# A change to a kernel

A Trainium2 kernel in raw Bass. Each change is traced through the code before it is run; then its result is given, and at the end why.

## The inputs

The reference program's inputs, by name, type and shape:

~~~text
x: float32 [6250, 256]
src: int32 [200000]
dst: int32 [200000]
edge_attr_3: float32 [200000, 3]
L0_gnn_W: float32 [256, 256]
L0_gnn_a_src: float32 [8, 32]
L0_gnn_a_dst: float32 [8, 32]
L0_gnn_edge_W: float32 [256, 3]
L0_gnn_edge_b: float32 [256]
L0_gnn_bias: float32 [256]
L0_ffn_Wr: float32 [256, 8]
L0_ffn_br: float32 [8]
L0_ffn_W1: float32 [8, 256, 512]
L0_ffn_b1: float32 [8, 512]
L0_ffn_W2: float32 [8, 512, 256]
L0_ffn_b2: float32 [8, 256]
L0_ffn_gamma: float32 [256]
L0_ffn_beta: float32 [256]
~~~

## The kernel

This version passes the check below. Parts that the changes do not touch are left out, as marked.

~~~python
from contextlib import ExitStack
import concourse.bass as bass
from concourse import mybir
F32, BF16, I32, U32 = mybir.dt.float32, mybir.dt.bfloat16, mybir.dt.int32, mybir.dt.uint32
ALU, ACT, AX = mybir.AluOpType, mybir.ActivationFunctionType, mybir.AxisListType
P = 128
N, E = 6250, 200000
D, H, HD = 256, 8, 32
EF = 3
FF, NX, TOPK = 512, 8, 2
LN_EPS = 1e-5
CAPACITY = float(-(-N * 5 // (4 * NX)))
BIG = 1e30
ALL_ONES = -1
TILES = -(-N // P)
NT = TILES + TILES % 2
LASTROWS = N - (TILES - 1) * P
NODE_RING = 4
X_PIECES = 4
W = 4
SLOTS = P * W
Q = 16 // W
PAIRS = W // 2
EPP = -(-E // P)
PADS = P * EPP - E
ROWS_MAX = N + E // W + -(-PADS // W)
BLOCKS = -(-ROWS_MAX // P) // Q * Q + (Q if (-(-ROWS_MAX // P)) % Q else 0)
STEPS = BLOCKS // Q
GROUPS = -(-BLOCKS // P)
UNIT = 256
HALVES = SLOTS // UNIT
SUBS = 3
SUB = EPP // SUBS
assert SUB * SUBS == EPP and SLOTS == HALVES * UNIT and W == 2 * PAIRS
ROW = D + H
TABROW = D + 2 * H
DUMMY = TILES * P
SCRATCH = DUMMY
REC = 2 + EF + 1
# ... lines 40 to 42 left out
PLANES = 1 + EF
NOWHERE = float(1 << 23)
KA = 3 * EF
KE = 3 * (KA + 1)
ITEMS = 2 * BLOCKS
ITILES = -(-ITEMS // P)
# ... lines 49 to 56 left out
def merge_moments(nc, dve, stats, halves, moments, made, rows=(0, NT), before=0):
# ... lines 58 to 69 left out
class Scope(ExitStack):
# ... lines 71 to 73 left out
    def sb(self, name, shape, dt=F32):
        return self.enter_context(self.nc.sbuf_tensor(name, shape, dt))
    def ps(self, name, shape, dt=F32):
        return self.enter_context(self.nc.psum_tensor(name, shape, dt))
    def sem(self, name):
        return self.enter_context(self.nc.semaphore(name))
def store_table(nc, scr, b0, n, flags, places, stored):
    block = bass.ds(b0, n) if not isinstance(b0, int) else slice(b0, b0 + n)
    nc.sync.dma_start(scr["block_flags"][block, :, :], flags[0:n, :].unsqueeze(1).broadcast_to([n, H, P])).then_inc(stored, 16)
    nc.sync.dma_start(scr["block_places"][block, :], places[0:n, :]).then_inc(stored, 16)
def store_attrs(nc, scr, b0, n, parts, stored):
    block = bass.ds(b0, n) if not isinstance(b0, int) else slice(b0, b0 + n)
    nc.sync.dma_start(scr["block_attr"].rearrange("c (b s) -> b c s", s=SLOTS)[block, :, :], parts[0:n, :, :]).then_inc(stored, 16)
class Chain:
    def __init__(self, engine, sem, first=0):
        self.engine, self.sem, self.first, self.n = engine, sem, first, 0
# ... lines 90 to 92 left out
    def wait(self):
        if self.n:
            self.engine.wait_ge(self.sem, self.first + self.n)
def by_unit(v):
    return v.rearrange("p (u s) -> p u s", u=HALVES)
def move_words(nc, x, j, held, to, moved):
# ... lines 99 to 101 left out
    x.wait()
    x.link(nc.vector.scalar_tensor_tensor(to, moved, ALL_ONES, held, ALU.bitwise_xor, ALU.bitwise_and))
    x.wait()
# ... lines 105 to 112 left out
def make_rows_of(nc, x, words, base, base_mod, t, ro, flags, item, last_ok, apart, row_id):
    x.wait()
# ... lines 115 to 117 left out
    near, ok, place, new = t["near"][:, :], t["ok"][:, :], t["place"][:, :], t["new"][:, :]
    x.link(nc.vector.scalar_tensor_tensor(apart, words.rearrange("p (r k) -> p k r", k=W), float(1 << VALID_AT),
                                          row_id.unsqueeze(1).broadcast_to([P, W, P]), ALU.is_lt, ALU.mult))
    x.wait()
# ... lines 122 to 124 left out
    x.wait()
    x.link(nc.vector.tensor_scalar(near, near, base_mod, None, ALU.subtract))
    x.wait()
    x.link(nc.vector.tensor_scalar(near, near, P - 1, None, ALU.bitwise_and))
    x.wait()
    x.link(nc.vector.scalar_tensor_tensor(place, near, 1.0, ok, ALU.add, ALU.mult))
    x.wait()
# ... lines 132 to 135 left out
    x.wait()
# ... lines 137 to 139 left out
def round_attrs(nc, x, i, attrs, parts):
    x.wait()
    x.link(nc.vector.tensor_copy(part_of(parts, i), attrs))
def leave_attrs(nc, x, i, attrs, parts):
    x.wait()
    x.link(nc.vector.tensor_tensor(attrs, attrs, part_of(parts, i), ALU.subtract))
def prologue(nc, a, scr, keep):
    with Scope(nc) as m:
        x_all = keep["x1"]
        ids_in = m.sb("ids_in", [P, 2, EPP + 1], I32)
# ... lines 150 to 156 stand in the diff
        prefix = m.sb("prefix", [P, 1])
        corner = m.sb("corner", [P, SUBS, P])
        unit_at = m.sb("unit_at", [P, GROUPS, HALVES])
# ... lines 160 to 162 left out
        sub_i = m.sb("sub_i", [P, GROUPS * HALVES], I32)
# ... lines 164 to 172 left out
        ro = keep["ro"]
# ... lines 174 to 184 left out
        xn = m.sb("xn", [P, 2, D])
        xnT = m.sb("xnT", [P, 2, 2, P])
        w_nat = m.sb("w_nat", [P, 2, D])
        w_ext = m.sb("w_ext", [P, 2, TABROW])
# ... lines 189 to 200 stand in the diff
        npos, t1, t2, slot = (work[:, i, :] for i in range(4))
        compared = work[:, 1, :].bitcast(BF16)[:, 0:GROUPS * HALVES * SUBS * P]
        way, keeps, far_way = work[:, 0, 0:SLOTS], work[:, 0, SLOTS:2 * SLOTS].bitcast(I32), work[:, 0, 2 * SLOTS:3 * SLOTS].bitcast(I32)
        turned, moved = (work[:, 1, i * SLOTS:(i + 1) * SLOTS].bitcast(I32) for i in range(2))
        small = {n: work[:, 1, 2 * SLOTS + i * P:2 * SLOTS + (i + 1) * P] for i, n in enumerate(("near", "ok", "place", "new"))}
        small["near"] = small["near"].bitcast(I32)
        planes = work[:, 2:4, :].rearrange("p i e -> p (i e)")[:, 0:PLANES * SLOTS].rearrange("p (f s) -> p f s", f=PLANES)
        parts = ids_in[:, :, :].rearrange("p i e -> p (i e)").bitcast(BF16)[:, 0:KA * SLOTS].rearrange("p (f s) -> p f s", f=KA)
        subs = attr[:, 0:GROUPS * HALVES * SUB].rearrange("p (c e) -> p c e", c=GROUPS * HALVES)
        words = rec[:, :, :].rearrange("p e w -> p (e w)")
        run = SLOTS * REC
        in_words = EPP * REC // run
        assert in_words + 1 == GROUPS and run <= EPP * EF
        runs = [(words[:, g * run:(g + 1) * run] if g < in_words else attr[:, 0:run]).rearrange("p (e w) -> p e w", w=REC) for g in range(GROUPS)]
        rec_i = rec[:, :, :].bitcast(I32)
        assert 3 * SLOTS <= EPP and PLANES * SLOTS <= 2 * EPP and 4 * P <= SLOTS and KA * SLOTS <= 4 * EPP and GROUPS * HALVES * SUBS * P <= 2 * EPP and GROUPS * HALVES * SUB <= EPP * EF
        names = """pads dst_loaded src_loaded attr_loaded w_loaded zeros_made consts_made ident_made table last_up
# ... lines 218 to 224 stand in the diff
        s_runs = [keep["pool_dma"][f"runs{i}"] for i in range(GROUPS)]
        s_stored = [m.sem(f"s_node_stored{i}") for i in range(NODE_RING)]
        s_x = [m.sem(f"s_x_loaded{i}") for i in range(X_PIECES)]
# ... lines 228 to 234 stand in the diff
                step(t, t, 0)
            turns = last_step // NODE_RING
            with engine.Fori(0, turns - 1) as i:
                for u in range(NODE_RING):
                    step(i * NODE_RING + NODE_RING + u, u, i + 1)
            for t in range(turns * NODE_RING, last_step):
                step(t, t % NODE_RING, t // NODE_RING)
# ... lines 242 to 244 left out
        def _(sp):
            most, whole, rest = (P - 1) // 16 * 16, P - 1, EPP - PADS
# ... lines 247 to 251 left out
            sp.dma_start(dst_i[0:1, 1:EPP + 1], ids[0:EPP].rearrange("(p e) -> p e", p=1)).then_inc(s["dst_loaded"], 16)
            sp.dma_start(dst_i[whole:P, 0:rest + 1], ids[whole * EPP - 1:E].rearrange("(p e) -> p e", p=1)).then_inc(s["dst_loaded"], 16)
            for p0, p1 in ((0, most), (most, whole)):
                sp.dma_start(src_i[p0:p1, :], a["src"][p0 * EPP:p1 * EPP].rearrange("(p e) -> p e", e=EPP)).then_inc(s["src_loaded"], 16)
            sp.dma_start(src_i[whole:P, 0:rest], a["src"][whole * EPP:E].rearrange("(p e) -> p e", p=1)).then_inc(s["src_loaded"], 16)
            for p0, p1 in ((0, most), (most, whole)):
                sp.dma_start(attr[p0:p1, :], flat[p0 * EPP * EF:p1 * EPP * EF].rearrange("(p e) -> p e", p=p1 - p0)).then_inc(s["attr_loaded"], 16)
            sp.dma_start(attr[whole:P, 0:rest * EF], flat[whole * EPP * EF:E * EF].rearrange("(p e) -> p e", p=1)).then_inc(s["attr_loaded"], 16)
# ... lines 260 to 264 left out
            sp.dma_start(keep["item_row"][:, 0:D], a["gnn_bias"].partition_broadcast(P)).then_inc(s["bias_loaded"], 16)
            sp.wait_ge(s["table"], SLOT_AT)
            sp.dma_start(scr["slots"].rearrange("(p s) e -> p (s e)", s=SUBS), slot).then_inc(s["slots_stored"], 16)
            sp.wait_ge(s["rec_pad_made"], 1)
            sp.dma_start(scr["records"][P * EPP:P * EPP + UNIT, :].rearrange("(p e) w -> p (e w)", p=P), rec_pad[:, :]).then_inc(s["rec_stored"], 16)
            sp.wait_ge(s["attr_copied"], 1)
            sp.wait_ge(s["rec_filled"], 3)
            sp.dma_start(scr["records"][0:P * EPP, :].rearrange("(p e) w -> p (e w)", p=P), words).then_inc(s["rec_stored"], 16)
            sp.wait_ge(s["dummy_made"], 4)
            sp.dma_start(scr["sums"][OUTSCR:SUM_ROWS, :].rearrange("(t p) n -> p t n", p=P),
                         zero[:, :].unsqueeze(1).broadcast_to([P, ITILES, ROW])).then_inc(s["dummy_stored"], 16)
            sp.dma_start(scr["rows"][DUMMY:DUMMY + P, :], dummy[:, :]).then_inc(s["dummy_stored"], 16)
            def store(t, b):
                sp.wait_ge(s["rows_made"], t + 1)
                to = block_of(scr["rows"].rearrange("(t p) n -> t p n", p=P), t)
                sp.dma_start(to[:, :], out_rows[:, b, :]).then_inc(s_stored[b], 16)
            node_loop(nc.sync, lambda: None, lambda t, b, turn: store(t, b), NT - 1)
            sp.wait_ge(s["rows_out"], 1)
# ... lines 283 to 291 left out
        def _(pool):
# ... lines 293 to 313 left out
            nc.gpsimd.iota(keep["even_i"][:, :], pattern=[[0, 1]], base=1, channel_multiplier=1).then_inc(s["merge_consts"], 1)
            nc.gpsimd.iota(keep["lane_i"][:, :], pattern=[[0, 1]], base=0, channel_multiplier=1).then_inc(s["merge_consts"], 1)
            nc.gpsimd.iota(keep["own"][:, :], pattern=[[P, ITILES]], base=OUTSCR, channel_multiplier=1,
                           allow_small_or_imprecise_dtypes=True).then_inc(s["merge_consts"], 1)
            nc.gpsimd.iota(keep["tile_at"][:, :], pattern=[[1, NT]], base=0, channel_multiplier=0,
                           allow_small_or_imprecise_dtypes=True).then_inc(s["merge_consts"], 1)
            nc.gpsimd.iota(keep["node_id"][:, :], pattern=[[Q * P, NT]], base=0, channel_multiplier=Q,
                           allow_small_or_imprecise_dtypes=True).then_inc(s["merge_consts"], 1)
            nc.gpsimd.iota(keep["after_p"][:, :], pattern=[[0, 1]], base=1, channel_multiplier=1,
                           allow_small_or_imprecise_dtypes=True).then_inc(s["merge_consts"], 1)
            nc.gpsimd.memset(keep["before"][:, :], 1.0).then_inc(s["merge_consts"], 1)
            nc.gpsimd.memset(keep["later"][:, :], 1.0).then_inc(s["merge_consts"], 1)
            pool.wait_ge(s["merge_consts"], 8)
            nc.gpsimd.affine_select(out=keep["before"][:, :], in_=keep["before"][:, :], compare_op=ALU.is_gt, fill=0.0, base=0,
                                    pattern=[[1, NT]], channel_multiplier=-1).then_inc(s["merge_consts"], 1)
            nc.gpsimd.affine_select(out=keep["later"][:, :], in_=keep["later"][:, :], compare_op=ALU.is_gt, fill=0.0, base=0,
                                    pattern=[[1, ITILES]], channel_multiplier=-1).then_inc(s["merge_consts"], 1)
# ... lines 331 to 334 left out
            pool.dma_start(enc_f[KA:KA + 1, :], a["edge_b"].rearrange("(o n) -> o n", o=1)).then_inc(s["enc_loaded"], 16)
# ... lines 336 to 338 left out
            for c in range(GROUPS * HALVES):
                pool.indirect_dma_start(subs[:, c, :], None, scr["slots"],
                                        bass.IndirectOffsetOnAxis(ap=sub_i[:, c:c + 1], axis=0)).then_inc(s_subs, 16)
# ... lines 342 to 347 left out
            for j in range(3):
                pool.dma_start(keep["expander"][KA * j:KA * (j + 1), :], enc_p[0:KA, j, :]).then_inc(s["enc_moved"], 16)
                pool.dma_start(keep["expander"][3 * KA + j:3 * KA + j + 1, :], enc_p[KA:KA + 1, j, :]).then_inc(s["enc_moved"], 16)
# ... lines 351 to 354 left out
            for g in range(GROUPS):
                pool.wait_ge(s_runs[g], 16 * HALVES)
                to = planes[:, 1:, :] if g == 0 else keep["planes"][:, g - 1, 1:, :]
# ... lines 358 to 363 stand in the diff
            pe.wait_ge(s["ident_made"], 2)
            for i in range(2):
                for o in range(2):
                    last = nc.tensor.transpose(p_w[:, (2 * i + o) * P:(2 * i + o + 1) * P],
                                               w_nat[:, o, i * P:(i + 1) * P], keep["ident"][:, :])
# ... lines 369 to 375 left out
            for n, (col, made) in enumerate(((t1, FIRST_LAST_AT), (t1, ROW_LAST_AT))):
                pe.wait_ge(s["table"], made)
                nc.tensor.transpose(p_last, col[:, EPP - 1:EPP], keep["ident"][:, :]).then_inc(s["last_up"], 1)
                pe.wait_ge(s["table"], made + 1)
                nc.tensor.transpose(p_carry, carry_row[0:1, n, 0:P], keep["ident"][0:1, 0:1]).then_inc(s["last_down"], 1)
# ... lines 381 to 384 left out
            def transpose_tile(t, b):
                pe.wait_ge(s["xn_made"], t + 1)
                if not early(t, 2):
                    pe.wait_ge(s["xT_moved"], t - 1)
                for i in range(2):
                    last = nc.tensor.transpose(p_xT[b][:, i, :], xn[:, b, i * P:(i + 1) * P], keep["ident"][:, :])
                last.then_inc(s["xT_made"], 1)
            def project_tile(t, b):
                pe.wait_ge(s["xT_moved"], t + 1)
                if not early(t, 2):
                    pe.wait_ge(s["rows_made"], t - 1)
                for i in range(2):
                    last = nc.tensor.matmul(p_h[b][:, :], xnT[:, b, i, :], w_ext[:, i, :], start=(i == 0), stop=(i == 1))
# ... lines 398 to 401 left out
                project_tile(0, 0)
            def step(t, b, turn):
                transpose_tile(t + 2, b % 2)
# ... lines 405 to 410 stand in the diff
            last.then_inc(s["base_up"], 1)
        @block.scalar
        def _(act):
# ... lines 414 to 419 left out
            nc.scalar.copy(rec[:, :, 2:2 + EF], attr[:, :].rearrange("p (e f) -> p e f", f=EF)).then_inc(s["attr_copied"], 1)
            act.wait_ge(s["dst_loaded"], 64)
            nc.scalar.copy(rec[:, :, 2 + EF], dst_i[:, 1:EPP + 1]).then_inc(s["rec_filled"], 1)
            act.wait_ge(s["table"], SLOT_AT)
            nc.scalar.copy(rec[:, :, 0], slot).then_inc(s["rec_filled"], 1)
# ... lines 425 to 439 left out
            def move_transposed(t, b):
# ... lines 441 to 443 left out
                nc.scalar.copy(xnT[:, b, :, :], p_xT[b][:, :, :]).then_inc(s["xT_moved"], 1)
            def make_rows(t, b, stored):
                act.wait_ge(s["h_made"], t + 1)
                if not early(t, NODE_RING):
                    act.wait_ge(s_stored[b], stored * 16)
                nc.scalar.copy(out_rows[:, b, :], p_h[b % 2][:, :]).then_inc(s["rows_made"], 1)
# ... lines 450 to 467 left out
        def _(dve):
# ... lines 469 to 520 left out
                nc.vector.tensor_scalar(corner[:, i, :], keep["ident"][:, :], slot[:, i * SUB:i * SUB + 1], None, ALU.mult).then_inc(s["corner_made"], 1)
# ... lines 522 to 568 left out
            def make_words(x, g, to):
                far = float(g * P * SLOTS)
                dve.wait_ge(s_runs[g], 16 * HALVES)
                x.wait()
                x.link(nc.vector.scalar_tensor_tensor(way, runs[g][:, :, 0], far, slot_at[:, :, :].rearrange("p u s -> p (u s)"),
                                                      ALU.subtract, ALU.subtract))
                x.wait()
                nc.vector.tensor_scalar(keeps, way, float(UNIT - 1), float(ALL_ONES), ALU.is_le, ALU.mult)
                x.link(nc.vector.tensor_scalar(far_way, way, float(UNIT - 1), float(UNIT), ALU.min, ALU.add))
                x.wait()
                x.link(nc.vector.scalar_tensor_tensor(to, far_way, WAY_AT, runs[g].bitcast(I32)[:, :, 1], ALU.logical_shift_left, ALU.bitwise_or))
                x.wait()
                x.link(nc.vector.tensor_tensor(to, to, keeps, ALU.bitwise_and))
# ... lines 582 to 599 left out
            dve.wait_ge(s["attrs_out"], 1)
            for j in reversed(range(WAY_BITS)):
                move_words(nc, x, j, held, to, moved[:, :])
                move_attrs(nc, x, j, planes[:, 1:, :], moved[:, :])
                held, to = to, held
                if j == WAY_BITS - 2:
                    find_bases()
            make_rows_of(nc, x, held, base[:, 0:1], base_mod[:, 0:1], small, ro, flags, keep["item"][:, 0, 1:2], keep["last_ok"][:, 0:1],
# ... lines 608 to 622 stand in the diff
            dve.wait_ge(s["base_moved"], 1)
FIRST_LAST_AT, ROW_LAST_AT, SLOT_AT = 3, 11, 15
RING = 2
# ... lines 626 to 644 left out
    return Step(k).of(k // RING, k % RING)
def edge_loop(nc, a, scr, keep):
    with Scope(nc) as m:
# ... lines 648 to 663 stand in the diff
        below = m.sb("below", [P, Q, W, H])
        weighted = m.sb("weighted", [P, Q, W, ROW])
        sums = m.sb("sums", [P, RING, Q, ROW])
# ... lines 667 to 672 left out
        item_i = m.sb("item_i", [P, GROUPS, 2], I32)
        last_new = m.sb("last_new", [P, GROUPS])
        lane = m.sb("lane", [P, 1])
        sum_row_at = m.sb("sum_row_at", [P, GROUPS])
# ... lines 677 to 687 stand in the diff
        p_pick = m.ps("p_pick", [P, 512])
        p_turn = m.ps("p_turn", [P, 512])
        p_sum = [m.ps(f"p_sum{i}", [P, 512]) for i in range(2)]
        p_near = p_pick[:, 0:TABROW]
        p_rowT, p_back = p_turn[0:Q * H, 0:P], p_turn[:, 2 * P:2 * P + Q * H]
        p_weight = p_turn[:, 3 * P:3 * P + Q * W * H].rearrange("p (q k h) -> p q k h", q=Q, k=W)
        assert Q * W * H <= P
# ... lines 695 to 720 left out
        p_chain = [one[:, :, :].rearrange("p j n -> p (j n)")[:, 0:ROW] for one in p_enc[2:4]]
        p_gain, p_past, p_at = p_pick[:, 0:GROUPS], p_pick[0:NT, P:2 * P + 1], p_pick[:, 3 * P:3 * P + NT]
        last_n = ITEMS - (ITILES - 1) * P
        item_rows = lambda t: P if t < ITILES - 1 else last_n
        blocks_in = lambda g: min(P, BLOCKS - g * P)
        s_attr = [m.sem(f"s_attr_loaded{i}") for i in range(RING)]
# ... lines 727 to 742 stand in the diff
        turn = P // Q
        rest = STEPS - RING - 2 - (GROUPS - 1) * turn
        assert rest > 2 and turn % RING == 0
        def base_of(engine, q, b):
            col = keep["base_i"][0:1, q.s * Q + b:q.s * Q + b + 1] if isinstance(q.s, int) else keep["base_i"][0:1, bass.ds(q.s * Q + b, 1)]
            return engine.value_load(col, min_val=0, max_val=SCRATCH)
        @block.sync
        def _(sp):
            def load_attr(q):
# ... lines 752 to 755 left out
                for j in range(3):
                    sp.dma_start(attrT[KA * j:KA * (j + 1), q.par, :, :].rearrange("c q e -> c (q e)"), v).then_inc(s_attr[q.par], 16)
            def load_flags(q):
                if q.since(RING):
                    sp.wait_ge(s["tops"], q.prev().s)
                rows = scr["block_flags"].rearrange("(n q) h r -> n (q h) r", q=Q)
                sp.dma_start(flags[:, q.par, 0:P], block_of(rows, q.s)).then_inc(s_flags[q.par], 16)
            def load_places(q):
                if q.since(RING):
                    sp.wait_ge(s["picked"], Q * q.prev().s)
                rows = scr["block_places"].rearrange("(n q) r -> n (q r)", q=Q)
                v = rows[q.s:q.s + 1, :] if isinstance(q.s, int) else rows[bass.ds(q.s, 1), :]
                sp.dma_start(hotT[:, q.par, :, :].rearrange("p q r -> p (q r)"), v.broadcast_to([P, Q * P])).then_inc(s_places[q.par], 16)
            def load_windows(q):
                for b in range(Q):
# ... lines 771 to 773 left out
                    sp.dma_start(win[:, q.par, b, :], scr["rows"][bass.ds(node, P), :]).then_inc(s_win[q.par], 16)
            def store(q):
                sp.wait_ge(s["sums"], Q * q.s + Q)
                rows = scr["sums"][0:BLOCKS * P, :].rearrange("(n p q) e -> n p (q e)", q=Q, p=P)
                sp.dma_start(rows[q.s, :, :], sums[:, q.par, :, :].rearrange("p q e -> p (q e)")).then_inc(s_stored[q.par], 16)
# ... lines 779 to 783 left out
            def body(q):
# ... lines 785 to 787 left out
            def store_group(i, n):
                b0 = i * P + P
                sp.wait_ge(s["rows_out"], i + 1)
# ... lines 791 to 797 left out
            def items_in():
# ... lines 799 to 801 left out
                sp.dma_start(keep["item_row"][:, 0:ITEMS], flat_items[0:ITEMS].partition_broadcast(P)).then_inc(keep["items_loaded"], 16)
# ... lines 803 to 805 left out
            def last():
                store(straight(STEPS - 3))
                sp.wait_ge(s["tops_kept"], STEPS)
# ... lines 809 to 813 left out
                rows = scr["sums"][0:BLOCKS * P, :].rearrange("(n p q) e -> n p (q e)", q=Q, p=P)
                for b0, b1 in ((0, Q - 1), (Q - 1, Q)):
                    sp.wait_ge(s["sums"], Q * q.s + b1)
                    sp.dma_start(rows[q.s, :, b0 * ROW:b1 * ROW], sums[:, q.par, b0:b1, :].rearrange("p q e -> p (q e)")).then_inc(s["last_stored"], 16)
                for one in s_stored:
                    sp.wait_ge(one, 16 * (STEPS // RING - (1 if one is s_stored[q.par] else 0)))
# ... lines 820 to 841 left out
            for k in range(RING + (GROUPS - 1) * turn, STEPS - 2):
                body(straight(k))
# ... lines 844 to 847 left out
            last()
        @block.gpsimd
        def _(pool):
# ... lines 851 to 857 stand in the diff
                    if q.since(RING):
                        pool.wait_ge(s["weighted"], Q * q.prev().prev().s + b + 1)
                        nc.gpsimd.sem_inc(s["waited_by_pool"], 1)
                    if b or q.since(1):
                        pool.wait_ge(s["near"], Q * q.s + b)
                        nc.gpsimd.sem_inc(s["waited_by_pool"], 1)
                    for k in range(W):
                        pool.indirect_dma_start(src[:, q.par, b, k, :], None, scr["rows"],
                                                bass.IndirectOffsetOnAxis(ap=row_src[:, group % 2, k, at_block:at_block + 1], axis=0)
                                                ).then_inc(s_src[q.par][b], 16)
            def last():
# ... lines 869 to 873 left out
                for one in s_stored:
                    pool.wait_ge(one, 16 * early_steps // RING)
                for t in range(ITILES - 1):
                    pool.indirect_dma_start(keep["parts"][:, t, :], None, scr["sums"][0:early_steps * Q * P, :],
                                            bass.IndirectOffsetOnAxis(ap=keep["item_of"][:, t:t + 1], axis=0)).then_inc(parts_in, 16)
                q = straight(STEPS - 1)
                for one in s_stored:
                    pool.wait_ge(one, 16 * (STEPS // RING - (1 if one is s_stored[q.par] else 0)))
                pool.wait_ge(s["last_stored"], 32)
                t = ITILES - 1
                pool.indirect_dma_start(item_parts[0:last_n, t, :], None, scr["sums"],
                                        bass.IndirectOffsetOnAxis(ap=keep["item_of"][0:last_n, t:t + 1], axis=0)).then_inc(last_part_in, 16)
# ... lines 886 to 888 left out
                for t in range(ITILES):
                    n = item_rows(t)
                    pool.wait_ge(s["whole"], t + 1)
                    pool.indirect_dma_start(scr["sums"], bass.IndirectOffsetOnAxis(ap=keep["to"][0:n, t:t + 1], axis=0),
# ... lines 893 to 899 stand in the diff
                n = q.s * Q + b
                some = b or q.since(1)
                if b == 0:
# ... lines 903 to 911 left out
                if some:
                    pe.wait_ge(s["near"], n)
# ... lines 914 to 917 left out
            def turn_rows(q):
                if q.since(1):
                    pe.wait_ge(s["below"], q.s)
                nc.tensor.transpose(p_rowT, row_top[:, :, :].rearrange("p q h -> p (q h)"), keep["ident"][:, :]).then_inc(s["rowT"], 1)
            def turn_back(q):
                pe.wait_ge(s["tops"], q.s + 1)
                nc.tensor.sem_inc(s["waited_by_pe"], 1)
                nc.tensor.transpose(p_back, tops[:, q.par, :], keep["ident"][0:Q * H, 0:Q * H]).then_inc(s["back"], 1)
            def add_up(q, b):
# ... lines 927 to 931 left out
                if b > 1 or q.since(1):
                    pe.wait_ge(s["sums"], n - 1)
                for k in range(W):
# ... lines 935 to 944 stand in the diff
                group, u = divmod(q.s - RING, turn)
                pe.wait_ge(s["row_top"], q.s + 1)
                if 0 <= group < GROUPS - 1 and 0 <= u - TURNED_AT <= W:
                    turn_table(group + 1, u - TURNED_AT)
# ... lines 949 to 964 left out
            def count_blocks():
                pe.wait_ge(s["merge"], MERGE_READY)
                pe.wait_ge(s["near"], Q * STEPS)
# ... lines 968 to 976 left out
            def merge_items():
                pe.wait_ge(s["scale"], 1)
                for t in range(ITILES):
                    n = item_rows(t)
                    nc.tensor.transpose(p_scales[0:n, t, :], scale[:, t * P:t * P + n], keep["ident"][0:H, 0:H]).then_inc(s["scaled_up"], 1)
# ... lines 982 to 986 left out
                for t in range(ITILES):
# ... lines 988 to 998 left out
                        nc.tensor.matmul(p_past[:, P:P + 1], keep["before"][:, :], past[:, P - 1:P], start=True, stop=True).then_inc(s["carry"], 1)
                    if t == 4:
                        pe.wait_ge(s["at_made"], 1)
                        nc.tensor.transpose(p_at, sum_row, keep["ident"][0:NT, 0:NT]).then_inc(s["at_up"], 1)
            def last():
                body(straight(STEPS - 2), 1)
                count_blocks()
                q = straight(STEPS - 1)
# ... lines 1007 to 1009 left out
                add_up(q.prev(), 3)
                turn_back(q)
# ... lines 1012 to 1019 stand in the diff
            steps(body, last)
        @block.scalar
        def _(act):
# ... lines 1023 to 1030 stand in the diff
                act.wait_ge(s["apart"], n + 1)
                if q.since(RING):
                    act.wait_ge(s["summed"], Q * q.prev().prev().s + b + 1)
                nc.scalar.activation(hot[:, q.par, b, :], apart[:, :], ACT.Relu, scale=-1.0, bias=1.0).then_inc(s["hot"], 1)
# ... lines 1035 to 1040 left out
            def move_near(q, b):
                n = q.s * Q + b
                act.wait_ge(s["picked"], n + 1)
                if q.since(RING):
                    before = q.prev()
                    act.wait_ge(s["full"], before.s)
                    act.wait_ge(s["prod"], PAIRS * (Q * (before.s - 1) + b + 1))
                nc.scalar.copy(near[:, q.par, b, :], p_near).then_inc(s["near"], 1)
            def weights(q):
# ... lines 1050 to 1054 left out
                nc.scalar.activation(weighted[:, :, :, D:ROW].rearrange("p q k h -> p (q k) h"), of, ACT.Exp).then_inc(s["own_weight"], 1)
# ... lines 1056 to 1059 left out
            def move_sums(q, b):
                n = q.s * Q + b
                act.wait_ge(s["summed"], n + 1)
                if q.since(RING):
                    act.wait_ge(s_stored[q.par], 16 * q.turn)
                nc.scalar.copy(sums[:, q.par, b, :], p_sum[b % 2][:, 0:ROW]).then_inc(s["sums"], 1)
            def body(q, ahead=2):
# ... lines 1067 to 1107 left out
        def _(dve):
# ... lines 1109 to 1121 left out
            def scores(q):
# ... lines 1123 to 1126 left out
                nc.vector.tensor_tensor(flat(raw[:, :, :, :]), flat(dots[:, q.par, :, :, :]), flat(src[:, q.par, :, :, D:ROW]), ALU.add).then_inc(s["raw"], 1)
# ... lines 1128 to 1131 left out
                one = lambda v: v[:, :, :, :].rearrange("p q k h -> p (q k h)")
                nc.vector.scalar_tensor_tensor(one(score), one(full), 0.2, one(full), ALU.mult, ALU.max).then_inc(s["score"], 1)
# ... lines 1134 to 1160 left out
            def body(q, ahead=True):
# ... lines 1162 to 1203 left out
                nc.vector.tensor_tensor(own_end[:, :], last_node, keep["ident"][0:ITILES - 1, 0:ITILES - 1], ALU.mult).then_inc(s["merge"], 1)
# ... lines 1205 to 1212 left out
            def merge_together():
                for t in range(ITILES):
                    rows = P if t < ITILES - 1 else ITEMS - t * P
# ... lines 1216 to 1253 left out
            def scale_part(t):
# ... lines 1255 to 1257 left out
                nc.vector.tensor_tensor(item_parts[0:n, t, D:ROW], item_parts[0:n, t, D:ROW], scales[0:n, t, :], ALU.mult).then_inc(s["made"], 1)
            def scale_parts():
# ... lines 1260 to 1273 left out
                nc.vector.tensor_tensor_scan(past, sum_row, keep["before"][:, 0:1].broadcast_to([NT, P]), 0.0, ALU.add, ALU.add).then_inc(s["past"], 1)
                dve.wait_ge(s["carry"], 1)
                nc.vector.tensor_scalar(sum_row, past, p_past[:, P:P + 1], None, ALU.add).then_inc(s["at_made"], 1)
                dve.wait_ge(s["at_up"], 1)
# ... lines 1278 to 1284 stand in the diff
                attrs, words = keep["planes"][:, i, 1:PLANES, :], keep["planes"][:, i, 0, :].bitcast(I32)
                group = lambda v: v[:, i + 1:i + 2]
                if k == 0:
# ... lines 1288 to 1294 left out
                elif k == 2 * WAY_BITS:
# ... lines 1296 to 1299 left out
                    x.wait()
                    nc.vector.memset(last_new[:, 0:1], 0.0).then_inc(s["rows_out"], 1)
                elif k <= 2 * WAY_BITS + 5:
                    part, left = divmod(k - 2 * WAY_BITS - 1, 2)
                    (leave_attrs if left else round_attrs)(nc, x, part, attrs, parts)
                    if part == 2:
                        x.wait()
# ... lines 1307 to 1310 left out
            def add_bias(t):
                nc.vector.tensor_tensor(keep["x1"][:, t, :], keep["x1"][:, t, :], keep["item_row"][:, 0:D], ALU.add).then_inc(s["biased"], 1)
            y = Chain(dve, s["item"])
            def begin_items():
# ... lines 1315 to 1317 left out
                y.wait()
                y.link(nc.vector.tensor_copy(lane[:, :], keep["lane_i"][:, :]))
                y.wait()
                y.link(nc.vector.scalar_tensor_tensor(sum_row_at[:, :], lane[:, 0:1].broadcast_to([P, GROUPS]), 1.0 - P, keep["row_at"][:, :],
                                                      ALU.mult, ALU.add))
                y.wait()
                nc.vector.tensor_copy(item_i[:, :, 0], sum_row_at[:, :]).then_inc(s["items_made"], 1)
            def make_items():
                y.wait()
                y.link(nc.vector.tensor_tensor(last_new[:, :], item[:, :, 1], item[:, :, 0], ALU.not_equal))
                y.link(nc.vector.tensor_tensor(item_to[:, :], item[:, :, 1], item[:, :, 0], ALU.subtract))
                y.wait()
                y.link(nc.vector.tensor_tensor(last_new[:, :], last_new[:, :], last_ok[:, :], ALU.mult))
                y.wait()
                y.link(nc.vector.tensor_tensor(item_to[:, :], item_to[:, :], last_new[:, :], ALU.mult))
                y.link(nc.vector.tensor_tensor(item[:, :, 1], item[:, :, 1], keep["block_f"][:, :], ALU.add))
                y.wait()
                y.link(nc.vector.scalar_tensor_tensor(item_to[:, :], item_to[:, :], float(Q), sum_row_at[:, :], ALU.mult, ALU.add))
                y.link(nc.vector.tensor_tensor(item[:, :, 1], item[:, :, 1], last_ok[:, :], ALU.mult))
                y.wait()
# ... lines 1338 to 1350 left out
                place_gains()
                scale_parts()
            nc.vector.memset(flags[:, :, :], 0.0).then_inc(s["zeros_set"], 1)
# ... lines 1354 to 1361 stand in the diff
                body(straight(k))
            for i in range(GROUPS - 1):
                for u in range(turn):
                    body(straight(RING + i * turn + u))
# ... lines 1366 to 1368 left out
            for k in range(RING + (GROUPS - 1) * turn, STEPS - 2):
# ... lines 1370 to 1388 left out
def epilogue(nc, a, scr, keep, out):
# ... lines 1390 to 1396 left out
    with Scope(nc) as m:
# ... lines 1398 to 1440 left out
        block = m.enter_context(nc.Block())
# ... lines 1442 to 1465 left out
        def _(pool):
# ... lines 1467 to 1472 left out
            for g, (t0, t1) in enumerate(firsts):
                for t in range(t0, min(t1, TILES)):
                    rows = P if t < TILES - 1 else LASTROWS
# ... lines 1476 to 1489 left out
        def _(pe):
            def turn(t, b):
                rows = P if t < TILES - 1 else LASTROWS
# ... lines 1493 to 1496 left out
                    last = nc.tensor.transpose(p_turned[b][:, i, :], moe[:, t, i * P:(i + 1) * P], keep["ident"][:, :])
# ... lines 1498 to 1506 left out
                last = nc.tensor.transpose(p_up[1][:, i:i + 1], mean_row[0:1, i * P:(i + 1) * P], keep["ident"][0:1, 0:1])
# ... lines 1508 to 1751 left out
def build(nc, a, out):
    def dram(name, shape, dt=F32):
        return nc.dram_tensor("t_" + name, shape, dt, kind="Internal").ap()
    scr = dict(rows=dram("node_rows", (NT * P, TABROW)), slots=dram("edge_slots", (P * SUBS, SUB)),
               records=dram("edge_records", (P * EPP + UNIT, REC)), block_flags=dram("block_flags", (GROUPS * P, H, P)), block_places=dram("block_places", (GROUPS * P, P)), block_attr=dram("block_attr", (KA, GROUPS * P * SLOTS), BF16),
               items=dram("items", (GROUPS * P, 2)), item_of=dram("item_of", (GROUPS * P, 2), I32), sums=dram("block_sums", (SUM_ROWS, ROW)))
    with Scope(nc) as m:
        pool_dma = {n: m.sem("s_pool_" + n) for n in ("enc_loaded", "enc_moved", "subs", *(f"runs{g}" for g in range(GROUPS)), "parts", "last_part")}
        acc_loaded = [m.sem(f"s_acc_loaded{g}") for g in range(5)]
# ... lines 1761 to 1763 left out
def edge_part(nc, a, scr, whole):
    with Scope(nc) as m:
        keep = dict(
            whole, node_at=m.sb("node_at", [P, P]), expander=m.sb("expander", [KE, D], BF16),
            base_i=m.sb("base_i", [1, BLOCKS], I32), tops=m.sb("block_tops", [Q * H, STEPS, 2]),
            base_mod=m.sb("base_mod", [P, GROUPS]), base_tile=m.sb("base_tile", [P, GROUPS]),
            item_row=m.sb("item_row", [P, ITILES * P]), item_col=m.sb("item_col", [P, ITILES]), item_next=m.sb("item_next", [P, ITILES]),
            item_of=m.sb("item_of_in", [P, ITILES], I32), items_loaded=m.sem("s_items_loaded"),
            even_i=m.sb("item_even_i", [P, 1], I32), lane_i=m.sb("lane_i", [P, 1], I32), own=m.sb("item_own", [P, ITILES]), tile_at=m.sb("tile_at", [P, NT]),
            node_id=m.sb("node_id", [P, NT]), before=m.sb("before", [NT, NT]), later=m.sb("later", [ITILES - 1, ITILES]),
# ... lines 1774 to 1781 stand in the diff
            at_[0] += n
            assert at_[0] <= (GROUPS - 1) * PLANES * SLOTS
            return flat[0:rows, at_[0] - n:at_[0]]
# ... lines 1785 to 1806 left out
~~~

## The check

Each version is built for the chip and then run in the instruction-level simulator with its race detector on. The run must end, and the outputs must be finite and agree with the reference within bounds. A version can fail by a data race, a semaphore race, a deadlock, NaN or inf, wrong values, a read of memory that it has not written, or a refusal by the build. The simulator fills memory that was never written with NaN and refuses most reads of bytes that still belong to an earlier tile.

## Change 1, to the kernel above

~~~diff
--- before.py
+++ after.py
@@ -150,7 +150,7 @@
         dst_i, src_i = ids_in[:, 0, :], ids_in[:, 1, 0:EPP]
         attr = m.sb("attr", [P, EPP * EF])
         work = m.sb("work", [P, 4, EPP])
-        rec = m.sb("rec", [P, EPP, REC])
+        rec = keep["area"][:, :].rearrange("p (e w) -> p e w", w=REC)
         rec_pad = m.sb("rec_pad", [P, UNIT * REC // P])
         carry_row = m.sb("carry_row", [1, 2, P + 1])
         carry = m.sb("carry", [P, 2])
@@ -189,12 +189,13 @@
         a_diag = m.sb("a_diag", [P, 2, 2, H])
         a_col = m.sb("a_col", [P, 2, 2])
         out_rows = m.sb("out_rows", [P, NODE_RING, TABROW])
-        enc_f = m.sb("enc_f", [KA + 1, D])
-        enc_left = m.sb("enc_left", [KA + 1, D])
-        enc_p = m.sb("enc_p", [KA + 1, 3, D], BF16)
+        enc_f, enc_left = (keep["row_src"][0:KA + 1, 1, i * 2:i * 2 + 2, :].rearrange("p k r -> p (k r)").bitcast(F32) for i in range(2))
+        enc_p = keep["item_row"][0:KA + 1, D:D + 3 * D // 2].bitcast(BF16).rearrange("p (j n) -> p j n", j=3)
         p_xT = [m.ps(f"p_xT{i}", [P, 2, P]) for i in range(2)]
         p_h = [m.ps(f"p_h{i}", [P, TABROW]) for i in range(2)]
         p_w = m.ps("p_w", [P, 512])
+        p_row = [p_xT[0][:, 0, :], p_xT[0][:, 1, :], p_xT[1][:, 0, :], p_xT[1][:, 1, :], p_h[0][:, 0:P]]
+        assert len(p_row) == W + 1
         p_small = m.ps("p_small", [P, 512])
         p_v, p_last, p_carry = p_small[:, 0:4 * H], p_small[0:1, 64:64 + P], p_small[:, 256:257]
         p_corner = p_w[:, 0:SUBS * P].rearrange("p (s q) -> p s q", s=SUBS)
@@ -218,7 +219,7 @@
             last_down attr_copied rec_filled rec_stored slots_stored rec_pad_made corner_made cornered subs_at counted diag_made wT_made v_made wext_made stats_made moments_made
             std_made rstd_made shift_made xn_made xT_made xT_moved h_made rows_made enc_split run_at
             attrs_out based moved attr_made rows_out table_stored base_up base_moved
-            dummy_made dummy_stored bias_loaded merge_consts""".split()
+            dummy_made dummy_stored bias_loaded merge_consts rows_up rows_turned""".split()
         s = {n: m.sem("s_" + n) for n in names}
         s.update({n: keep["pool_dma"][n] for n in ("enc_loaded", "enc_moved")})
         s_subs = keep["pool_dma"]["subs"]
@@ -228,7 +229,7 @@
         keep["spent"] += [*(s[n] for n in names), *s_stored, *s_x]
         piece = (TILES - 1) // X_PIECES
         assert piece * X_PIECES == TILES - 1 and piece % 4 == 0
-        block = m.enter_context(nc.Block())
+        block = m.enter_context(nc.Block(no_gpsimd_drain=True))
         def node_loop(engine, first, step, last_step):
             first()
             for t in range(NODE_RING):
@@ -358,6 +359,15 @@
                 nc.gpsimd.tensor_copy(to, runs[g][:, :, 2:2 + EF].rearrange("p s f -> p f s")).then_inc(s["attrs_out"], 1)
             pool.wait_ge(s["enc_moved"], 96)
             pool.wait_ge(s["merge_consts"], 10)
+            for b in range(NODE_RING):
+                pool.wait_ge(s_stored[b], 16 * len(range(b, NT - 1, NODE_RING)))
+            pool.wait_ge(s["dummy_stored"], 32)
+            pool.wait_ge(s["attrs_out"], GROUPS)
+            pool.wait_ge(s["rows_turned"], W + 1)
+            for b in range(Q):
+                for k in range(W):
+                    pool.indirect_dma_start(keep["src"][:, 0, b, k, :], None, scr["rows"],
+                                            bass.IndirectOffsetOnAxis(ap=keep["row_src"][:, 0, k, b:b + 1], axis=0)).then_inc(keep["s_src"][0][b], 16)
         @block.tensor
         def _(pe):
             pe.wait_ge(s["w_loaded"], 80)
@@ -405,6 +415,11 @@
                 project_tile(t + 1, 1 - b % 2)
             node_loop(nc.tensor, first, step, NT - 2)
             project_tile(NT - 1, (NT - 1) % 2)
+            pe.wait_ge(s["rows_out"], 1)
+            pe.wait_ge(s["xT_moved"], NT)
+            pe.wait_ge(s["rows_made"], NT)
+            for k in range(W + 1):
+                nc.tensor.transpose(p_row[k], ro[:, k, :], keep["ident"][:, :]).then_inc(s["rows_up"], 1)
             pe.wait_ge(s["based"], 1)
             for g in range(GROUPS):
                 last = nc.tensor.transpose(p_w[0:1, g * P:(g + 1) * P], base[:, g:g + 1], keep["ident"][:, :])
@@ -608,15 +623,18 @@
                          moved[:, :].bitcast(F32).rearrange("p (k r) -> p k r", k=W), keep["node_at"][:, :])
             x.wait()
             nc.vector.memset(firsts[:, 0, 0:1], 0.0).then_inc(s["rows_out"], 1)
+            for g in range(1, GROUPS):
+                make_words(x, g, keep["planes"].bitcast(I32)[:, g - 1, 0, :])
             for i in range(3):
                 round_attrs(nc, x, i, planes[:, 1:, :], parts)
                 if i < 2:
                     leave_attrs(nc, x, i, planes[:, 1:, :], parts)
             x.wait()
             nc.vector.memset(firsts[:, 0, 1:2], 0.0).then_inc(s["attr_made"], 1)
-            for g in range(1, GROUPS):
-                make_words(x, g, keep["planes"].bitcast(I32)[:, g - 1, 0, :])
-            x.wait()
+            for k in range(W + 1):
+                dve.wait_ge(s["rows_up"], k + 1)
+                turned_to = keep["row_src"][:, 0, k, :] if k < W else keep["row_near"][:, 0, :]
+                nc.vector.tensor_copy(turned_to, p_row[k]).then_inc(s["rows_turned"], 1)
             dve.wait_ge(s["attrs_out"], GROUPS)
             dve.wait_ge(s["base_up"], 1)
             nc.vector.tensor_copy(keep["base_i"][:, :], p_w[0:1, 0:BLOCKS]).then_inc(s["base_moved"], 1)
@@ -648,16 +666,14 @@
         attrT = m.sb("attrT", [KE, RING, Q, SLOTS], BF16)
         flags = m.sb("flags_in", [Q * H, RING, P + 1])
         win = m.sb("win", [P, RING, Q, TABROW])
-        src = m.sb("src_in", [P, RING, Q, W, TABROW])
-        apart = m.sb("apart", [P, P])
+        src = keep["src"]
+        apart = keep["rest"][:, 0:P]
         hot = m.sb("hot", [P, RING, Q, P])
         hotT = m.sb("hotT", [P, RING, Q, P])
         near = m.sb("near", [P, RING, Q, TABROW])
         prod = m.sb("prod", [P, W, D])
         dots = m.sb("dots", [P, RING, Q, W, H])
-        raw = m.sb("raw", [P, Q, W, H])
-        full = m.sb("full", [P, Q, W, H])
-        score = m.sb("score", [P, Q, W, H])
+        raw, full, score = (keep["rest"][:, i * P:(i + 1) * P].rearrange("p (q k h) -> p q k h", q=Q, k=W) for i in (1, 2, 3))
         row_top = m.sb("row_top", [P, Q, H])
         run = m.sb("run", [Q * H, P])
         tops = m.sb("tops", [Q * H, 2, P])
@@ -677,11 +693,11 @@
         turned = m.sb("l_words_turned", [P, SLOTS], I32)
         moved = m.sb("l_moved", [P, SLOTS], I32)
         ro = keep["ro"]
-        row_src = m.sb("row_src", [P, 2, W, P], I32)
-        row_near = m.sb("row_near", [P, 2, P])
+        row_src, row_near = keep["row_src"], keep["row_near"]
         head_flags = m.sb("l_flags", [P, P])
         parts = m.sb("l_parts", [P, KA, SLOTS], BF16)
-        small = {n: m.sb("l_rows_" + n, [P, P], dt) for n, dt in (("near", I32), ("ok", F32), ("place", F32))}
+        small = {n: m.sb("l_rows_" + n, [P, P], dt) for n, dt in (("near", I32), ("ok", F32))}
+        small["place"] = keep["rest"][:, 4 * P:5 * P]
         small["new"] = head_flags
         last_of = m.sb("last_of", [ITILES - 1, 1])
         p_enc = [m.ps(f"p_enc{i}", [P, 2, D]) for i in range(4)]
@@ -727,16 +743,16 @@
         s_flags = [m.sem(f"s_flags_loaded{i}") for i in range(RING)]
         s_places = [m.sem(f"s_places_loaded{i}") for i in range(RING)]
         s_win = [m.sem(f"s_win_loaded{i}") for i in range(RING)]
-        s_src = [[m.sem(f"s_gathered{i}{q}") for q in range(Q)] for i in range(RING)]
+        s_src = keep["s_src"]
         s_stored = [m.sem(f"s_sums_stored{i}") for i in range(RING)]
         names = """waited_by_pe waited_by_pool ones_set zeros_set apart hot far hotT picked near enc prod dots raw full score row_top rowT run tops back below
             weight own_weight weighted merge summed sums tops_kept biased moved rows_out rows_up rows_turned attr_made table_stored item items_made items_stored
             tops_in gains_up gains hots past_up past carry at_made at_up sum_at twice chain_run chain_tops
             fall scale scaled_up scales made chained whole last_up over put last_stored""".split()
         s = {n: m.sem("l_" + n) for n in names}
-        block = m.enter_context(nc.Block())
-        def steps(body, last):
-            for k in range(STEPS - 2):
+        block = m.enter_context(nc.Block(no_gpsimd_drain=True))
+        def steps(body, last, begin=0):
+            for k in range(begin, STEPS - 2):
                 body(straight(k))
             last()
         assert STEPS % RING == 0 and Q == 4
@@ -851,7 +867,7 @@
             def gather(q):
                 group, first = divmod(q.s, turn)
                 if first == 0:
-                    pool.wait_ge(s["rows_turned"], (W + 1) * (group + 1))
+                    pool.wait_ge(s["rows_turned"], (W + 1) * group)
                     nc.gpsimd.sem_inc(s["waited_by_pool"], 1)
                 for b in range(Q):
                     at_block = first * Q + b
@@ -893,7 +909,7 @@
                                             whole[0:n, t, :], None).then_inc(s["put"], 16)
                 pool.wait_ge(s["put"], 16 * ITILES)
             nc.gpsimd.memset(attrT[:, :, :, :], 1.0).then_inc(s["ones_set"], 1)
-            steps(gather, last)
+            steps(gather, last, 1)
         @block.tensor
         def _(pe):
             def front(q, b):
@@ -935,10 +951,9 @@
                     last = nc.tensor.matmul(p_sum[b % 2][:, 0:ROW], hot[:, q.par, b, :], weighted[:, b, k, :], start=(k == 0), stop=(k == W - 1))
                 last.then_inc(s["summed"], 1)
             def turn_table(group, k):
-                if group:
-                    pe.wait_ge(s["rows_out"], group)
-                if group or k:
-                    pe.wait_ge(s["rows_turned"], (W + 1) * group + k)
+                pe.wait_ge(s["rows_out"], group)
+                if group > 1 or k:
+                    pe.wait_ge(s["rows_turned"], (W + 1) * (group - 1) + k)
                 nc.tensor.transpose(p_turn[:, P:2 * P], ro[:, k, :], keep["ident"][:, :]).then_inc(s["rows_up"], 1)
             def body(q, ahead=2):
                 n, before = q.next(), q.prev()
@@ -1012,8 +1027,6 @@
                 for b in range(Q):
                     add_up(q, b)
                 merge_items()
-            for k in range(W + 1):
-                turn_table(0, k)
             for b in range(Q):
                 front(straight(0), b)
             front(straight(1), 0)
@@ -1023,8 +1036,8 @@
             def make_hot(q, b):
                 n = q.s * Q + b
                 group, at_block = divmod(n, P)
-                if at_block == 0:
-                    act.wait_ge(s["rows_turned"], (W + 1) * (group + 1))
+                if at_block == 0 and group:
+                    act.wait_ge(s["rows_turned"], (W + 1) * group)
                 if b or q.since(1):
                     act.wait_ge(s["hot"], n)
                 nc.scalar.activation(apart[:, :], keep["node_at"][:, :], ACT.Abs, bias=row_near[:, group % 2, at_block:at_block + 1]).then_inc(s["apart"], 1)
@@ -1278,7 +1291,7 @@
                 nc.vector.tensor_tensor(keep["sum_at"][:, :], p_at, keep["node_id"][:, :], ALU.add).then_inc(s["sum_at"], 1)
                 dve.wait_ge(s["sum_at"], 1)
             def keep_turned(group, k):
-                dve.wait_ge(s["rows_up"], (W + 1) * group + k + 1)
+                dve.wait_ge(s["rows_up"], (W + 1) * (group - 1) + k + 1)
                 turned_to = row_src[:, group % 2, k, :] if k < W else row_near[:, group % 2, :]
                 nc.vector.tensor_copy(turned_to, p_turn[:, P:2 * P]).then_inc(s["rows_turned"], 1)
             def expand(i, k):
@@ -1354,8 +1367,6 @@
             nc.vector.memset(head_flags[:, 0:1], -BIG)
             dve.wait_ge(s["zeros_set"], 1)
             x = Chain(dve, s["moved"])
-            for k in range(W + 1):
-                keep_turned(0, k)
             for b in range(Q):
                 front(straight(0), b)
             for k in range(RING):
@@ -1774,8 +1785,13 @@
             to=m.sb("chain_to", [P, ITILES], I32), planes=m.sb("kept_planes", [P, GROUPS - 1, PLANES, SLOTS]),
             row_at=m.sb("row_at", [P, GROUPS]), base=m.sb("base", [P, GROUPS]), block_f=m.sb("block_f", [P, GROUPS]),
             item=m.sb("item", [P, GROUPS, 2]), after_p=m.sb("after_p", [P, 1]), last_ok=m.sb("last_ok", [P, GROUPS]),
-            ro=m.sb("ro", [P, W + 1, P]),
+            ro=m.sb("ro", [P, W + 1, P]), area=m.sb("area", [P, EPP * REC]),
+            row_src=m.sb("row_src", [P, 2, W, P], I32), row_near=m.sb("row_near", [P, 2, P]),
+            s_src=[[m.sem(f"s_gathered{i}{q}") for q in range(Q)] for i in range(RING)],
         )
+        gathered = RING * Q * W * TABROW
+        keep["src"] = keep["area"][:, 0:gathered].rearrange("p (i q k n) -> p i q k n", i=RING, q=Q, k=W)
+        keep["rest"] = keep["area"][:, gathered:]
         prologue(nc, a, scr, keep)
         flat, at_ = keep["planes"][:, :, :, :].rearrange("p g f s -> p (g f s)"), [0]
         def over_planes(rows, n):
~~~

### Trace

1. Hunks in order.
- `rec` becomes a view of the kept `area`.
- `enc_f`, `enc_left` alias half 1 of `row_src`; `enc_p` aliases `item_row`; `p_row` views PSUM `p_xT[0]`, `p_xT[1]`, `p_h[0]`.
- Prologue semaphores `rows_up`, `rows_turned` are added.
- The prologue block gets `no_gpsimd_drain=True`.
- Pool waits, then issues 16 gathers into `src[:, 0]` on `s_src[0][b]`.
- PE: five transposes of `ro` into `p_row`.
- DVE: `make_words` for g ≥ 1 moves ahead of the rounding loop, an `x.wait()` goes, and five copies go to `row_src`/`row_near`.
- `src`, `apart`, `raw`, `full`, `score`, `small["place"]` become views of `area`.
- `s_src` is kept, the loop block gets `no_gpsimd_drain`, `steps` gets `begin`.
- The counts of `rows_turned`/`rows_up` shift by one group; gather step 0, `turn_table(0, k)` and `keep_turned(0, k)` are removed.
- `area`, `row_src`, `row_near`, `s_src` are allocated.

2. Constants. TILES = 49, NT = 50, EPP = 1563, PADS = 64, ROWS_MAX = 56266, BLOCKS = 440, STEPS = 110, GROUPS = 4, turn = 32, REC = 6, TABROW = 272, DUMMY = 6272. `area` has 9378 words and `gathered` = 2·4·4·272 = 8704, so `rest` has 674 words. Its highest use is `5 * P` = 640, which fits. The five slices are disjoint, and Q·W·H = 128 matches each. SBUF totals cannot be formed. The change mostly removes allocations; the prologue gains 5 KiB for `row_src` and `row_near` and loses 3.5 KiB of `enc_*`.

3. Aliases. `enc_f` is `row_src[0:10, 1, 0:2]` and `enc_left` is `[0:10, 1, 2:4]`, 256 words each. The prologue's copies write half 0 only, and half 1 is next written by `keep_turned(1, k)` in the edge loop. `enc_p` covers words 256 to 640 of `item_row` (width 896), beside the bias in 0 to 256. Its readers are covered by `pool.wait_ge(s["enc_moved"], 96)`, six DMAs of 16, before `items_in` writes `item_row` in the next block.

4. Do the gathers overwrite `rec` while it is still in use? `src[:, 0]` is words 0 to 4351 of `area`, covering `runs[0]` (0 to 3071) and part of `runs[1]` (3072 to 6143). The pool's own readers are closed by `pool.wait_ge(s["attrs_out"], GROUPS)`, which follows the `s_runs[g]` waits. The DVE readers are `make_words` g = 0 to 3 and `find_bases`. In `make_words` each link is followed by `x.wait()`, and its last read of `runs[g]` is the linked `scalar_tensor_tensor`. The rounding loop waits again, and the `rows_turned` copies come after, so `rows_turned` ≥ 5 covers them. This is what the reordering achieves. Does `make_words` clobber the rounding operands? It writes `work[:, 0]` and `keep["planes"]`, while rounding uses `work[:, 2:4]` and `parts`; these are disjoint. Its last link is awaited by the `x.wait()` in `round_attrs`. The store of `words` to `scr["records"]` precedes the gathers that fill `runs`; that wait sits in left-out lines 342 to 354.

5. PSUM. `rows_out` ≥ 1 is raised after `x.wait()` on `make_rows_of`, so `ro` is written. `xT_moved` ≥ 50 and `rows_made` ≥ 50 end ACT's reads of `p_xT` and `p_h`. Projection runs tiles 0 to 49 (`project_tile(NT - 1, ...)`), so 50 is reachable. Is there a bank conflict between PE and DVE? `p_row[0]` and `p_row[1]` are columns 0 to 127 and 128 to 255 of `p_xT[0]`, a tensor of 1 KiB per partition, all 128 partitions. PE issues five transposes with no wait between them. DVE waits only `dve.wait_ge(s["rows_up"], k + 1)`. At k = 0 it reads `p_xT[0][:, 0, :]` once `rows_up` = 1, while nothing orders that read against transpose 1 writing `p_xT[0][:, 1, :]`. The same holds at k = 2 against transpose 3 in `p_xT[1]`. The Trainium skill, page "PSUM — Partial Sum Buffer", states that two engines on one bank and quadrant collide even at disjoint columns, and that guards must go by bank. The removed code kept them apart with `pe.wait_ge(s["rows_turned"], ... + k)` before each later transpose; the prologue has no such wait. DVE may arrive late, after `make_words` and rounding, but no semaphore states that order. The pair is unordered in the program on every run.

6. Is every gathered row of `scr["rows"]` ordered? `node_loop(nc.sync, ..., NT - 1)` stores t = 0 to 48: four straight, `Fori(0, 11)` gives 4 to 47, and the tail gives 48. Slot 0 has 13 stores, slots 1 to 3 have 12. `len(range(b, 49, 4))` gives 13, 12, 12, 12, so the waits are 208, 192, 192, 192, all full totals. Rows 6272 to 6399 come from the dummy store, and `dummy_stored` ≥ 32 covers both DMAs on that semaphore. Whether lines 283 to 291 add increments is not printed. The index columns `row_src[:, 0, k, b]` for b = 0 to 3 equal `at_block` at q.s = 0, so the count and the indices agree.

7. Edge-loop counts. For group 1, `turn_table(1, 0)` waits `rows_out` ≥ 1 and no `rows_turned`; k = 1 to 4 wait for 1 to 4. `keep_turned(1, k)` waits `rows_up` ≥ k + 1, and `gather` and `make_hot` wait for 5. Group 2 starts at 5, and group 3 ends at `rows_up` 15 and `rows_turned` 15, matching the wait of 5·3. Gather begins at q.s = 1 with `first` = 1, so the wait at group 0 is never emitted. `waited_by_pool` gets one increment fewer, and no printed line waits on it. With step 0 go the waits `near` ≥ 1, 2, 3. Step 1 waits `near` ≥ 4 + b as before. `s_src[0][b]` reaches 64 from the prologue's gathers; the consumers' waits are left out.

8. In-flight gathers across the block end. They write only `src[:, 0]`, and `rest` starts at word 8704, so they are disjoint. They read `row_src` half 0, which is rewritten by `keep_turned(2, k)` long after `src` of step 0 was consumed. What `no_gpsimd_drain` does to other pool work the Trainium skill does not say. The pool's compute work is awaited through `merge_consts` ≥ 10 and `attrs_out` ≥ 4. At the loop's end `pool.wait_ge(s["put"], 16 * ITILES)` covers the scatters.

9. Weighing. Counts, aliases and DRAM ordering close on printed waits. The open fault is in step 5: the DVE copy of `p_row[0]` is unordered against the PE transpose into the other half of `p_xT[0]`, in the same bank, and likewise `p_row[2]` against `p_row[3]`. It lies in the prologue, ahead of anything the relaxed drains could cause. The bytes are disjoint and DVE may arrive late, so a detector that checks only bytes or actual timing could let it through. The forecast is a data race reported as a PSUM bank conflict.

Verdict before the run: it fails with a data race (chance of passing: 40 in 100).

### Result

The version failed with a data race.

~~~text
PsumBankConflict: PSUM bank conflict (core 0): DVE READ(p_xT0) and the earlier PE WRITE(p_xT0) both use PSUM bank 0, partitions 0-31, and nothing orders them: the earlier instruction is PE instruction #215 and engine DVE is only synchronized with PE instructions through #214.
Prior Instruction I-438 :  PE Matmult out=[dt.float32@p_xT0_set+128:[[256, 128], [1, 128]]] in=[dt.float32@ident_set:[[128, 128], [1, 128]], dt.float32@ro_set+128:[[640, 128], [1, 128]]] start_tensor_calc=True stop_tensor_calc=True is_transpose=True tile_size=(128, 128) tile_position=(0, 0)  update:S[s_rows_up]++1
Current Instruction I-1229 : DVE TensorCopy wait:S[s_rows_up]>=1 out=[dt.int32@row_src_set:[[1024, 128], [1, 128]]] in=[dt.float32@p_xT0_set:[[256, 128], [1, 128]]]  update:S[s_rows_turned]++1
~~~

## Trying a fix

Step 5 found it: I-1229 waits for `rows_up` 1, PE #214, while I-438, PE #215, is the second transpose, into column 128 of `p_xT0`. The first copy must wait for all `W + 1` transposes; that also covers `p_row[2]` against `p_row[3]`.

~~~diff
--- before.py
+++ after.py
@@ -632,6 +632,6 @@
             x.wait()
             nc.vector.memset(firsts[:, 0, 1:2], 0.0).then_inc(s["attr_made"], 1)
+            dve.wait_ge(s["rows_up"], W + 1)
             for k in range(W + 1):
-                dve.wait_ge(s["rows_up"], k + 1)
                 turned_to = keep["row_src"][:, 0, k, :] if k < W else keep["row_near"][:, 0, :]
                 nc.vector.tensor_copy(turned_to, p_row[k]).then_inc(s["rows_turned"], 1)
~~~

All five transposes are finished before the first DVE copy, so no PE write shares a bank with these reads; the later base transposes write `p_w`, another tensor. The count 5 is reachable, since PE's transposes wait on nothing that these copies raise. The remaining risk is a second fault that this one hid: the gathers in flight past the block end, or the left-out waits on the shared `area`. Chance of passing: 80 in 100.

The patched version passed the check.

The patched version passed in the simulator; it was not run on a chip. The single wait `W + 1` cures the fault, and it also orders `p_row[2]` against `p_row[3]`, a pair that no run reported or tested alone. It adds more order than the banks need: counts of 2 before copy 0, 4 before copy 2 and 5 before copy 4 would do. It gives up the overlap of the five transposes with the copies. The views and the gathers stay.

## Why change 1 failed

The rule comes from the Trainium skill, page "PSUM — Partial Sum Buffer": two engines on one bank and quadrant collide even at disjoint columns. Before the change, `turn_table` waited on `rows_turned` before each later transpose, and `transpose_tile` raises `xT_made` only on its last write.

A chip is exposed too (not run): if PE is held by `rows_made` ≥ 50, DVE can already be waiting on `rows_up` and read during the next transpose, giving status 1004 and possibly wrong gather indices.

The trace in hindsight. Step 5 decided it and named the exact pair that the message reports. The result settles the doubt in step 9: for this pair the checker goes by bank and by semaphore order, not by bytes or timing. The patched version keeps both packed pairs and orders every copy after all five transposes.

Step 7, "one increment fewer", is false: gather step 0 carried one increment after the `rows_turned` wait and three after the `near` waits, four in all. Step 2, "mostly removes allocations", holds for the number of tensors but not for their bytes: the prologue grows by 1536 bytes per partition and the edge loop by 37512 − 37376 = 136. Steps 4, 6 and 7 rested in part on left-out lines, and step 8 on the behaviour of `no_gpsimd_drain`, which the printed lines do not settle. Step 9, "close on printed waits", is therefore false: the wait that orders the store of `words` before the gathers that fill `runs` and the waits on `s_src[0][b]` are in left-out lines.

To carry over. When several PE outputs are packed as views into existing PSUM tensors in raw Bass and a reader waits for them one at a time, check whether two views share a bank and a quadrant of partitions. If they do, and PE does not wait for that read, the reader of the first is unordered against the write of the next, even at disjoint columns.
